# A change to a kernel

A Trainium2 kernel in raw Bass. Each change is traced through the code before it is run; then its result is given, and at the end why.

## The inputs

The reference program's inputs, by name, type and shape:

~~~text
L0_attn_X: float32 [4, 1024, 256]
L0_attn_Wq: float32 [256, 256]
L0_attn_Wk: float32 [256, 256]
L0_attn_Wv: float32 [256, 256]
L0_attn_Wo: float32 [256, 256]
L0_ffn_SU_ug: float32 [256]
L0_ffn_SU_dp: float32 [1024]
L0_ffn_Wscale_ug: float32 [2048]
L0_ffn_Wscale_dp: float32 [256]
L0_ffn_W_up: float32 [1024, 256]
L0_ffn_W_gate: float32 [1024, 256]
L0_ffn_W_down: float32 [256, 1024]
~~~

## The kernel

This version passes the check below. Parts that the changes do not touch are left out, as marked.

~~~python
import concourse.bass as bass
from concourse import mybir
from contextlib import ExitStack
F32 = mybir.dt.float32
F32R = mybir.dt.float32r
BF16 = mybir.dt.bfloat16
ALU = mybir.AluOpType
ACT = mybir.ActivationFunctionType
AX = mybir.AxisListType
P = 128
B, T, D, H, DH = (4, 1024, 256, 16, 16)
INTER = 1024
SCALE = DH ** (-0.5)
EPS = 1e-05
CH = 512
NTOK = B * T
NCHUNK = NTOK // CH
QC = T // CH
TPC = CH // P
DC = D // P
IB = INTER // P
TB = T // P
HG = 4
NG = H // HG
NU = B * NG
NPAIR = HG // 2
SLOT = 64
ROWS = 3 * DH
IMAGES = 2 * DH
VW = 2 * DH
# ... lines 31 to 33 left out
SUMS = CH * H // P
LAST = NCHUNK - 1
# ... lines 36 to 49 left out
def key_blocks(s):
    c, js = STEPS[s]
    at = 0
# ... lines 53 to 59 left out
QUARTERS = 4
# ... lines 61 to 65 left out
ORDER = (3, 4, 5, 0, 6, 1, 7, 2)
# ... lines 67 to 80 left out
for m, j in enumerate(j for k in range(NCHUNK) for place in range(PLACES) for j in jobs_in(k, place)):
# ... lines 82 to 87 left out
NR = NS // 2
NROUND = NR * (NU + 1)
ROUND_TILES = 4
steps_at = lambda z: (z // NR - 1, 2 * (z % NR)) if z >= NR else None
# ... lines 92 to 108 stand in the diff
    todo += gates_and_ups(n)
# ... lines 110 to 116 stand in the diff
jobs_at = [[] for _ in range(NROUND)]
for v in range(NU):
    jobs_at[NR * v + 2].append(('rows', v, 0))
    jobs_at[NR * v + NR].append(('rows', v, 1))
# ... lines 121 to 126 stand in the diff
for z in range(NROUND):
    budget = EARLY_COST * (z + 1) if z < NR else min(
        total, EARLY_COST * NR + (total - EARLY_COST * NR) * (z + 1 - NR) / (FFN_END - NR))
    done += cost_of(jobs_at[z])
    closed = False
    while todo and done + COST[todo[0][0]] / 2 <= budget + 1e-9 and len(jobs_at[z]) < MOST + (z < NR) + 1:
        j = todo[0]
        if closed and j[0] == 'down':
            break
        closed = closed or (j[0] == 'down' and ends_turn(j))
# ... lines 137 to 139 left out
job_round = {j: z for z in range(NROUND) for j in jobs_at[z]}
PAIR_A, PAIR_B, PAIR_C = ((0, 1), (2, 3), (4, 5))
KEPT = 6
pair_of, bank_of, before_of = ({}, {}, {})
holder = {bank: None for bank in range(7)}
def give(what, banks):
    before_of[what] = [x for m, x in enumerate(holder[b] for b in banks) if x and x not in [holder[b] for b in banks[:m]]]
    for bank in banks:
        holder[bank] = what
kept_open = False
for z in range(NROUND):
# ... lines 151 to 156 left out
    for what, banks in zip(s0 + s1[:1], (PAIR_A, PAIR_C, PAIR_A)):
        pair_of[what] = banks
    pair_of.update(zip(tiles, (PAIR_B, PAIR_B, PAIR_C, PAIR_C) if now else (PAIR_B, PAIR_C, PAIR_B, PAIR_C)))
    pair_of.update((what, PAIR_B) for what in s1[1:])
    for what in s0[:1] + tiles[:1] + s0[1:] + s1[:1] + tiles[1:3 if now else 2]:
# ... lines 162 to 164 left out
    for m, j in enumerate(jobs):
# ... lines 166 to 168 left out
        if turn_of(j) not in bank_of:
# ... lines 170 to 174 left out
            assert bank != KEPT or not kept_open
            bank_of[turn_of(j)] = bank
            give(turn_of(j), (bank,))
        if j[0] == 'down':
            kept_open = not ends_turn(j)
    if not jobs and not now:
        for what in tiles[2:]:
            give(what, pair_of[what])
# ... lines 183 to 188 stand in the diff
        give(('piece', ch, o), (bank_of['piece', ch, o],))
HID_AT = 16512
NA, NUP = (3, 2)
QK_LOADS = 8
class Shared:
    def __init__(self, nc, ctx):
        sb = lambda name, shape, dt=F32: ctx.enter_context(nc.sbuf_tensor(name, shape, dt))
        sem = lambda name: ctx.enter_context(nc.semaphore(name))
        self.raw = sb('raw', [P, 2 * IB * CH])
        self.hid_hi = nc.alloc_sbuf_tensor_at('hid_hi', [P, IB, CH], F32R, offset=HID_AT)
        self.hid_lo = nc.alloc_sbuf_tensor_at('hid_lo', [P, IB, CH], F32R, offset=HID_AT + 4 * IB * CH)
        self.ident = sb('ident', [P, P])
# ... lines 201 to 203 left out
        self.q_s = [sb('q_s0', [P, QC, NPAIR, CH], F32R)]
# ... lines 205 to 213 left out
        self.y_sb = sb('y_sb', [P, DC, CH])
        self.half_gate = sb('half_gate', [P, IB])
        self.half_both = sb('half_both', [P, IB])
        self.half_down = sb('half_down', [P, DC])
        self.rstd = sb('rstd', [P, NCHUNK, TPC])
        self.shift_x = sb('shift_x', [P, NCHUNK, TPC])
        self.qk_out = [sem(f'qk_out{i}') for i in range(2)]
        self.v_out = [sem(f'v_out{i}') for i in range(2)]
        self.qk_in = [[sem(f'qk_in{i}{h}') for h in range(QC)] for i in range(2)]
        self.gate_ok, self.up_ok, self.t_ok, self.a_ok, self.u_ok = (
            sem('gate_ok'), sem('up_ok'), sem('t_ok'), sem('a_ok'), sem('u_ok'))
        self.hid_ok, self.hh_ok, self.hl_ok, self.down_ok = (sem('hid_ok'), sem('hh_ok'), sem('hl_ok'), sem('down_ok'))
        self.ty_ok, self.y_ok = (sem('ty_ok'), sem('y_ok'))
        self.y_out = [sem(f'y_out{o}') for o in range(DC)]
def load_qk(eng, scr, q, k, v, half, done):
    b, g = divmod(v, NG)
    for which, dst, lead, tail in ((0, q, DH, 0), (1, k, 0, IMAGES)):
        for e in range(2):
            for row, n in ((SLOT * e + lead, IMAGES), (SLOT * e + tail, DH)):
                src = scr['qk'][which, b, half, 0:n, g, e, :, :]
                eng.dma_start(dst[row:row + n, half, :, :].bitcast(F32), src).then_inc(done, 16)
def ffn_features(pe, ps, sh, bank, ib, first_col, done):
    cols = slice(first_col + ib * P, first_col + (ib + 1) * P)
    terms = [(w, a, d) for d in range(DC)
             for w, a in ((sh.wug_hi, sh.xh), (sh.wug_hi, sh.xl), (sh.wug_lo, sh.xh))]
    for m, (w, a, d) in enumerate(terms):
        last = pe.matmul(ps[:, bank, :], w[:, d, cols], a[:, d, :], start=m == 0, stop=m == len(terms) - 1)
    last.then_inc(done, 1)
def ffn_down(pe, ps, sh, bank, n, o, q):
    per = IB // QUARTERS
    pe.wait_ge(sh.hl_ok, nth_hid(n, per * (q + 1)))
    cols = slice(o * P, (o + 1) * P)
# ... lines 246 to 249 left out
    last.then_inc(sh.down_ok, 1)
def gate_tanh(act, ps, sh, bank, n, ib):
# ... lines 252 to 255 left out
    act.activation(sh.a_sb[:, m % NA, :], ps[:, bank, :], ACT.Tanh, scale=sh.half_gate[:, ib:ib + 1]).then_inc(sh.t_ok, 1)
# ... lines 257 to 262 left out
def outer_tanh(act, ps, sh, bank, n, o):
    act.wait_ge(sh.down_ok, nth_down(n, o, QUARTERS - 1) + 1)
    if n:
        act.wait_ge(sh.y_out[o], 16 * n)
    act.activation(sh.y_sb[:, o, :], ps[:, bank, :], ACT.Tanh, scale=sh.half_down[:, o:o + 1]).then_inc(sh.ty_ok, 1)
def gated_part(dve, ps, sh, bank, n, ib):
    m = nth_hid(n, ib)
    dve.wait_ge(sh.t_ok, m + 1)
    dve.scalar_tensor_tensor(sh.a_sb[:, m % NA, :], sh.a_sb[:, m % NA, :], 1.0, ps[:, bank, :],
                             ALU.add, ALU.mult).then_inc(sh.a_ok, 1)
def outer_gate(dve, ps, sh, bank, n, o):
    dve.wait_ge(sh.ty_ok, DC * n + o + 1)
    dve.scalar_tensor_tensor(sh.y_sb[:, o, :], sh.y_sb[:, o, :], 1.0, ps[:, bank, :],
                             ALU.add, ALU.mult).then_inc(sh.y_ok, 1)
def hidden(pool, sh, n, ib):
# ... lines 278 to 280 left out
    pool.tensor_tensor(sh.a_sb[:, m % NA, :], sh.a_sb[:, m % NA, :], sh.u_sb[:, m % NUP, :],
                       op=ALU.mult).then_inc(sh.hid_ok, 1)
def wait_hidden(eng, sh, n, ib):
    eng.wait_ge(sh.hid_ok, nth_hid(n, ib) + 1)
    if n:
        eng.wait_ge(sh.down_ok, nth_down(n - 1, DC - 1, ib // 2) + 1)
def hidden_low(pool, sh, n, ib):
    m = nth_hid(n, ib)
    pool.wait_ge(sh.hh_ok, m + 1)
    pool.tensor_tensor(sh.hid_lo[:, ib, :], sh.a_sb[:, m % NA, :], sh.hid_hi[:, ib, :].bitcast(F32),
                       op=ALU.subtract).then_inc(sh.hl_ok, 1)
def store_gate(eng, scr, sh, n, o):
    eng.wait_ge(sh.y_ok, DC * n + o + 1)
    eng.dma_start(scr['gate'][n, o], sh.y_sb[:, o, :]).then_inc(sh.y_out[o], 16)
def first_block(nc, ps, io, scr, sh):
# ... lines 296 to 304 left out
    PART = 2 * INTER // NUG
    ctx = ExitStack()
    with ctx:
        sb = lambda name, shape, dt=F32: ctx.enter_context(nc.sbuf_tensor(name, shape, dt))
        sem = lambda name: ctx.enter_context(nc.semaphore(name))
# ... lines 310 to 322 left out
        x_sb = sb('x_sb', [P, 2, TPC, D])
# ... lines 324 to 332 left out
        small_in, d_in = (sem('small_in'), sem('wd_in'))
        table_in = [sem(f'table_in{h}') for h in range(QC)]
        scales_ok = sem('scales_ok')
        qkv_in = [sem(f'qkv_in{i}') for i in range(2)]
        ug_in = [sem(f'ug_in{i}') for i in range(2)]
        x_in = [sem(f'x_in{i}') for i in range(2)]
        ones_ok, ident_ok, ones_set = (sem('ones_ok'), sem('ident_ok'), sem('ones_set'))
# ... lines 340 to 352 left out
        def _(eng):
            def load_x(k):
                eng.dma_start(x_sb[:, k % 2], x_d[ORDER[k]]).then_inc(x_in[k % 2], 16)
            def load_ug(i):
                src = io['wug'].rearrange('(c p) n -> p c n', p=P)
                eng.dma_start(wug[:, i % 2], src[:, :, i * PART:(i + 1) * PART]).then_inc(ug_in[i % 2], 16)
            def load_table(half):
                cols = slice(half * CH, (half + 1) * CH)
                eng.dma_start(table[:, :, cols], io['table'][:, :, cols]).then_inc(table_in[half], 16)
            def store_kinds(k, which):
                b, half = divmod(ORDER[k], QC)
# ... lines 364 to 371 left out
            def store_v(k, n):
                eng.wait_ge(v_taken, 2 * k + n + 1)
                b, half = divmod(ORDER[k], QC)
# ... lines 375 to 411 left out
        def _(pool):
# ... lines 413 to 425 left out
            def fold_down(stage):
# ... lines 427 to 430 left out
                src, dst = (wd[:, i].rearrange('p (a two b) n -> p a two b n', two=2, b=step)
# ... lines 432 to 472 left out
        def _(pe):
# ... lines 474 to 494 left out
            def features(c, which):
                turn = ('QK'[which], c)
# ... lines 497 to 499 left out
                for o in range(DC):
                    cols = slice((2 * which + o) * P, (2 * which + o + 1) * P)
                    terms = [(w, a, d) for d in range(DC)
# ... lines 503 to 507 left out
            def values(c):
# ... lines 509 to 511 left out
                for n in range(2):
                    for t in range(2):
                        tok = slice((2 * n + t) * P, (2 * n + t + 1) * P)
                        terms = [(a, w, d) for d in range(DC)
# ... lines 516 to 581 left out
        def _(act):
            def normalise(c):
                act.wait_ge(x_in[c % 2], 16 * (c // 2 + 1))
                act.wait_ge(centred, c + 1)
                for t in range(TPC):
                    last = act.activation(x_sb[:, c % 2, t, :], x_sb[:, c % 2, t, :], ACT.Identity,
                                          bias=sh.shift_x[:, ORDER[c], t:t + 1],
                                          scale=sh.rstd[:, ORDER[c], t:t + 1])
# ... lines 590 to 622 left out
            src = io['wqkv'].rearrange('(c p) n -> p c n', p=P)
# ... lines 624 to 668 left out
        def _(dve):
# ... lines 670 to 682 left out
            def centre(c):
                dve.wait_ge(rstd_ok, c + 1)
                dve.scalar_tensor_tensor(sh.shift_x[:, ORDER[c], :], moments[:, c % 2, :, 0], -1.0, sh.rstd[:, ORDER[c], :],
                                         ALU.mult, ALU.mult).then_inc(centred, 1)
            def take_xl(c):
                bank = pair_at['X', c]
                dve.wait_ge(xh_ok, c + 1)
                dve.tensor_tensor(xl[c % 2][:, :, :], ps[:, bank:bank + 2, :], xh[c % 2][:, :, :].bitcast(F32),
                                  op=ALU.subtract).then_inc(xl_ok, 1)
            def turn(c, which):
                bank = pair_at['QK'[which], c]
                half = ORDER[c] % QC
                pos = slice(half * CH, (half + 1) * CH)
                dve.wait_ge(table_in[half], 16)
                dve.wait_ge(qk_ok, 2 * c + which + 1)
                if c:
                    dve.wait_ge(kind_lo_ok[which], c)
                dve.tensor_tensor(rot[which][:, 0], ps[:, bank:bank + 2, :], table[:, 0:2, pos], op=ALU.mult)
                dve.tensor_tensor(rot[which][:, 1], ps[:, bank:bank + 2, :], table[:, 1:3, pos],
                                  op=ALU.mult).then_inc(turned, 1)
            def kinds_low(c, which):
                dve.wait_ge(kind_hi_ok[which], c + 1)
                dve.tensor_tensor(kinds[which][:, 2:4, :], rot[which][:, :, 0, :], kinds[which][:, 0:2, :].bitcast(F32),
                                  op=ALU.subtract).then_inc(kind_lo_ok[which], 1)
# ... lines 707 to 713 left out
            def weights_low(i):
                bank = pair_at['W', i]
                dve.wait_ge(w_hi, i + 1)
                if i < NUG:
                    for o in range(DC):
                        cols = slice(i * PART, (i + 1) * PART)
# ... lines 720 to 728 left out
            def weights_rest(part):
                cols = slice(0, 2 * D) if part == 0 else slice(2 * D, 3 * D)
                dve.wait_ge(wq_hi, part + 1)
                dve.tensor_tensor(wqkv_lo[:, :, cols], wqkv[:, :, cols], wqkv_hi[:, :, cols].bitcast(F32),
                                  op=ALU.subtract).then_inc(wq_ok, 1)
# ... lines 734 to 746 left out
            dve.tensor_scalar_mul(su_ug_s[:, :], su_ug[:, :], float(D) ** (-0.5)).then_inc(scale_ok, 1)
# ... lines 748 to 751 left out
            dve.tensor_tensor(sh.half_both[:, :], sh.half_gate[:, :], ws_ug[:, 0:IB], op=ALU.mult).then_inc(scales_ok, 1)
# ... lines 753 to 778 left out
def second_block(nc, ps, io, scr, sh):
    x_d = io['x'].rearrange('(c t p) d -> c p t d', t=TPC, p=P)
    xt_d = io['xt'].rearrange('(o p) (c n) -> c p o n', p=P, n=CH)
    out_d = io['out'].rearrange('(o p) (c n) -> c o p n', p=P, n=CH)
    NEARLY = 2
    ctx = ExitStack()
    with ctx:
        sb = lambda name, shape, dt=F32: ctx.enter_context(nc.sbuf_tensor(name, shape, dt))
        sem = lambda name: ctx.enter_context(nc.semaphore(name))
        q_s = sh.q_s + [sb('q_s1', [P, QC, NPAIR, CH], F32R)]
# ... lines 789 to 791 left out
        wo_hi = sb('wo_hi', [P, DC, D], F32R)
        wo_lo = sb('wo_lo', [P, DC, D], F32R)
        shift = sb('shift', [HG * TPC, 2, QC, P], F32R)
        mx = sb('mx', [P, 2, 3, HG, TPC])
        mx_high = sb('mx_high', [P, 2, HG, TPC])
        probs = sb('probs', [P, 2, NPAIR, 2, CH])
        o_raw = [sb(f'o_raw{c}', [P, CH]) for c in range(QC)]
        x_sb = sb('x_ffn', [P, TPC, D])
        sums = sb('sums', [P, 2, SUMS])
        inverse = sb('inverse', [P, 2, SUMS])
        spread = sb('spread', [P, DC, CH])
        o_in = sb('o_in', [P, DC, CH])
        o_hi = sb('o_hi', [P, DC, CH], F32R)
# ... lines 805 to 814 stand in the diff
            sem('tile_ok'), sem('tile_read'), sem('high_ok'), sem('mt_ok'), sem('shift_ok'))
        scored, exp_ok, cut, pv_ok, o_taken = (
            sem('scored'), sem('exp_ok'), sem('cut'), sem('pv_ok'), sem('o_taken'))
        v_in, v_set = (sem('v_in'), sem('v_set'))
        o_out = [[sem(f'o_out{c}{i}') for i in range(2)] for c in range(QC)]
        x_in, xn_ok, xt_ok, xh_ok, xl_ok = (sem('xb_in'), sem('xbn_ok'), sem('xbt_ok'), sem('xbh_ok'), sem('xbl_ok'))
        sums_in, heads_in, spread_in, more_in, inv_out = (
            [sem(f'{name}{i}') for i in range(2)] for name in ('sums_in', 'heads_in', 'spread_in', 'more_in', 'inv_out'))
# ... lines 823 to 828 stand in the diff
        def heads_stored(eng, u, c):
            b, g = divmod(u, NG)
            eng.wait_ge(o_out[c][b % 2], 16 * (NG * (b // 2) + g + 1))
        @block.sync
        def _(eng):
            def load_unit(v, half):
                if v >= 2:
                    eng.wait_ge(scored, NPAIR * nth_step(v - 2, 6 if half == 0 else NS - 1) + NPAIR)
                load_qk(eng, scr, q_s[v % 2], k_s[v % 2], v, half, sh.qk_in[v % 2][half])
            def load_v(v):
# ... lines 839 to 841 left out
                eng.dma_start(v_raw[:, :, :], scr['v'][b, g]).then_inc(v_in, 16)
            def load_rows(v, c):
                eng.wait_ge(shift_ok, QC * v + c + 1)
                for e in range(2):
                    row = SLOT * e + ROWS
                    heads = slice(NPAIR * TPC * e, NPAIR * TPC * (e + 1))
                    eng.dma_start(q_s[v % 2][row:row + 1, c, :, :].bitcast(F32),
                                  shift[heads, v % 2, c, :].bitcast(F32)).then_inc(row_in[c][v % 2], 16)
            def store_heads(u, c):
                b, g = divmod(u, NG)
                eng.wait_ge(o_taken, QC * u + c + 1)
                eng.dma_start(scr['heads'][QC * b + c, g], o_raw[c][:, :]).then_inc(o_out[c][b % 2], 16)
            def load_x(n):
                if nth_x(n):
                    eng.wait_ge(xt_ok, DC * nth_x(n))
# ... lines 857 to 885 stand in the diff
                for o in range(DC):
                    eng.wait_ge(sh.y_out[o], 16 * (ch + 1))
# ... lines 888 to 895 stand in the diff
            load_x(NEARLY + 1)
            eng.wait_ge(ones_set, 1)
            for half in range(QC):
                load_unit(1, half)
            for z in range(NROUND):
                v, r = divmod(z, NR)
                if r == 0 and 2 <= v < NU:
                    load_unit(v, 1)
                if r == 1:
                    if v >= 2:
                        store_heads(v - 2, 1)
                    if v < NU:
# ... lines 908 to 919 stand in the diff
                    keep_inverse(at(z, 'keep'))
                if at(z, 'spread') is not None:
                    spread_inverse(at(z, 'spread'))
                if at(z, 'more') is not None:
                    load_more(at(z, 'more'))
                if at(z, 'out') is not None:
                    for o in range(DC):
                        store_out(at(z, 'out'), o)
                if r == 0 and v >= 1:
                    load_rows(v - 1, 1)
                if r == 3 and v < NU:
                    load_rows(v, 0)
                    if 2 <= v + 1 < NU:
                        load_unit(v + 1, 0)
# ... lines 934 to 949 stand in the diff
        def _(pool):
            def cut_ahead(u, s, p):
                if not diagonal(s):
                    return
# ... lines 954 to 966 left out
            def take_values(v):
# ... lines 968 to 970 left out
                pool.tensor_copy(v_ones[v % 2][:, :, :, 0:DH],
                                 v_raw[:, :, :].rearrange('p t (h d) -> p t h d', d=DH)).then_inc(v_set, 1)
            def scale_heads(ch):
                pool.wait_ge(heads_in[ch % 2], 16 * DC * (ch // 2 + 1))
                pool.wait_ge(spread_in[ch % 2], 16 * DC * (ch // 2 + 1))
                pool.tensor_tensor(heads_of(ch), heads_of(ch), spread_of(ch), op=ALU.mult).then_inc(scaled, 1)
            def low_part(ch):
                pool.wait_ge(high, ch + 1)
                pool.wait_ge(scaled, ch + 1)
# ... lines 980 to 991 stand in the diff
                if now:
                    for p in range(NPAIR):
                        cut_ahead(*now, p)
# ... lines 995 to 1000 left out
                for j in ups(z - 1):
                    hidden_low(pool, sh, *j[1:])
                if now:
# ... lines 1004 to 1021 stand in the diff
                for kind, n, m, *p in before_of[what]:
                    if kind == 'scores':
                        pe.wait_ge(exp_ok, NPAIR * nth_step(n, m) + p[0] + 1)
                    elif kind == 'tile':
                        pe.wait_ge(tile_read, nth_tile(n, m) + 1)
                    elif kind == 'turn':
                        pe.wait_ge(xl_ok, DC * nth_x(n) + m + 1)
                    elif kind == 'gate':
                        pe.wait_ge(sh.a_ok, nth_hid(n, m) + 1)
                    elif kind == 'up':
                        pe.wait_ge(sh.u_ok, nth_hid(n, m) + 1)
                    elif kind == 'down':
# ... lines 1034 to 1039 stand in the diff
                i, part, w, pairs = TILES[k]
                banks = pair_of['tile', v, k]
                q, keys = (q_s[v % 2], k_s[v % 2])
                if k in (0, LOW_TILES):
# ... lines 1044 to 1046 left out
                for n, p in enumerate(pairs):
                    for e in range(2):
                        rows = slice(SLOT * e, SLOT * e + ROWS)
# ... lines 1050 to 1052 left out
                if masked:
                    for late in range(2):
                        for e in range(2):
                            rows = slice(SLOT * e, SLOT * (e + 1))
                            cols = slice(SLOT * (e + 1 - late), SLOT * (e + 1 - late) + P)
# ... lines 1058 to 1061 left out
            def scores(u, s, p):
# ... lines 1063 to 1067 left out
                for j, col, q0, w in key_blocks(s):
                    for e in range(2):
                        rows = slice(SLOT * e, SLOT * (e + 1))
# ... lines 1071 to 1074 left out
            def weigh(u, s):
# ... lines 1076 to 1081 left out
                if js[0] == 0 and QC * u + c:
                    pe.wait_ge(o_taken, QC * u + c)
# ... lines 1084 to 1089 left out
            def rows_up(v, c):
                wait_banks(('rows', v, c))
# ... lines 1092 to 1096 left out
                pe.transpose(ps[0:TPC * HG, bank_of['rows', v, c], 0:P], m.rearrange('p h t -> p (h t)'),
                             sh.ident[:, :]).then_inc(mt_ok, 1)
            def turn_x(n, d):
                wait_banks(('turn', n, d))
                pe.wait_ge(xn_ok, nth_x(n) + 1)
                for t in range(TPC):
                    last = pe.transpose(ps[:, bank_of['turn', n, d], t * P:(t + 1) * P], x_sb[:, t, d * P:(d + 1) * P],
                                        sh.ident[:, :])
                last.then_inc(xt_ok, 1)
            def piece(ch, o):
                turn = ('piece', ch, o)
                wait_banks(turn)
                pe.wait_ge(high, ch + 1)
                pe.wait_ge(low, ch + 1)
# ... lines 1111 to 1122 stand in the diff
                    rows_up(n, m)
                elif kind == 'turn':
# ... lines 1125 to 1130 stand in the diff
                    ffn_down(pe, ps, sh, bank_of[turn_of(j)], n, m, j[3])
                else:
                    wait_banks(j)
                    if m == 0 and kind == 'gate' and nth_x(n) >= 0:
                        pe.wait_ge(xh_ok, DC * (nth_x(n) + 1))
                        pe.wait_ge(xl_ok, DC * (nth_x(n) + 1))
                    ffn_features(pe, ps, sh, bank_of[j], m, INTER if kind == 'gate' else 0,
                                 sh.gate_ok if kind == 'gate' else sh.up_ok)
            for z in range(NROUND):
# ... lines 1140 to 1155 left out
                for m, j in enumerate(jobs_at[z]):
                    if not now and m == len(jobs_at[z]) // 2:
# ... lines 1158 to 1160 left out
                if now:
                    scores(u, s + 1, 1)
                    for t in tiles[3:]:
                        max_tile(*t)
# ... lines 1165 to 1173 stand in the diff
                w = WIDTH[s]
                n = nth_step(u, s)
                act.wait_ge(scored, NPAIR * n + p + 1)
                if n >= 2:
                    act.wait_ge(pv_ok, n - 1)
                bank = pair_of['scores', u, s, p][0]
                act.activation(probs[:, n % 2, p, :, 0:w], ps[:, bank:bank + 2, 0:w], ACT.Exp,
                               scale=SCALE).then_inc(exp_ok, 1)
            def take_shift(v, c):
                act.wait_ge(mt_ok, QC * v + c + 1)
                if v >= 2:
                    act.wait_ge(row_in[c][v % 2], 32 * (v // 2))
                act.mul(shift[:, v % 2, c, :], ps[0:TPC * HG, bank_of['rows', v, c], 0:P], -1.0).then_inc(shift_ok, 1)
            def normalise(n):
                act.wait_ge(x_in, 16 * (nth_x(n) + 1))
                for t in range(TPC):
                    last = act.activation(x_sb[:, t, :], x_sb[:, t, :], ACT.Identity, bias=sh.shift_x[:, n, t:t + 1],
                                          scale=sh.rstd[:, n, t:t + 1])
                last.then_inc(xn_ok, 1)
            def take_xh(n, d):
                act.wait_ge(xt_ok, DC * nth_x(n) + d + 1)
                act.wait_ge(sh.up_ok, IB * n)
                act.copy(sh.xh[:, d, :], ps[:, bank_of['turn', n, d], :]).then_inc(xh_ok, 1)
            def hidden_high(n, ib):
                wait_hidden(act, sh, n, ib)
                act.copy(sh.hid_hi[:, ib, :], sh.a_sb[:, nth_hid(n, ib) % NA, :]).then_inc(sh.hh_ok, 1)
            def take_heads(u, c):
                act.wait_ge(pv_ok, NS * u + (C0_STEPS if c == 0 else NS))
                if u:
                    heads_stored(act, u - 1, c)
                act.copy(o_raw[c][:, :], ps[:, PV_BANK, :]).then_inc(o_taken, 1)
            def high_part(ch):
# ... lines 1206 to 1212 stand in the diff
                    take_shift(n, m)
                elif kind == 'turn':
                    take_xh(n, m)
                elif kind == 'gate':
                    gate_tanh(act, ps, sh, bank_of[j], n, m)
                elif kind == 'up':
                    take_up(act, ps, sh, bank_of[j], n, m)
                elif kind == 'down' and ends_turn(j):
                    outer_tanh(act, ps, sh, bank_of['down', n, m], n, m)
            for z in range(NROUND):
# ... lines 1223 to 1231 left out
                if at(z, 'high') is not None:
                    high_part(at(z, 'high'))
# ... lines 1234 to 1237 left out
                    exponentials(now[0], now[1] + 1, 0)
                for j in jobs_at[z]:
                    job(j)
                if now:
# ... lines 1242 to 1254 stand in the diff
                i, part, w, pairs = TILES[k]
                banks = pair_of['tile', v, k]
                kind = 0 if i < TPC else 1 + part
                if k == 0 and v >= 2:
                    dve.wait_ge(mt_ok, QC * (v - 1))
# ... lines 1260 to 1277 left out
            def take_xl(n, d):
                dve.wait_ge(xh_ok, DC * nth_x(n) + d + 1)
                dve.tensor_tensor(sh.xl[:, d, :], ps[:, bank_of['turn', n, d], :], sh.xh[:, d, :].bitcast(F32),
                                  op=ALU.subtract).then_inc(xl_ok, 1)
            def invert(ch):
# ... lines 1283 to 1296 stand in the diff
                    take_xl(n, m)
                elif kind == 'gate':
                    gated_part(dve, ps, sh, bank_of[j], n, m)
                elif kind == 'down' and ends_turn(j):
# ... lines 1301 to 1306 stand in the diff
                ahead = 3 if steps_at(z) else 2
                early = len(jobs) if steps_at(z) else len(jobs) // 2
                for t in tiles[:ahead]:
                    read_tile(*t)
                for j in jobs[:early]:
                    job(j)
                for t in tiles[ahead:]:
                    read_tile(*t)
                for j in jobs[early:]:
# ... lines 1316 to 1328 stand in the diff
        'v': nc.dram_tensor('scr_v', (B, NG, P, TB, HG * DH), F32).ap(),
        'gate': nc.dram_tensor('scr_gate', (NCHUNK, DC, P, CH), F32).ap(),
        'heads': nc.dram_tensor('scr_heads', (NCHUNK, NG, P, CH), F32).ap(),
        'inv': nc.dram_tensor('scr_inv', (NCHUNK, H, CH), F32).ap(),
    }
    with nc.psum_tensor('ps', [P, 8, CH], F32) as ps:
        with ExitStack() as ctx:
            sh = Shared(nc, ctx)
            first_block(nc, ps, io, scr, sh)
            second_block(nc, ps, io, scr, sh)
def kernel(L0_attn_X, L0_attn_Wq, L0_attn_Wk, L0_attn_Wv, L0_attn_Wo, L0_ffn_SU_ug, L0_ffn_SU_dp, L0_ffn_Wscale_ug,
# ... lines 1340 to 1368 left out
    io = {n: nc.dram_tensor('in_' + n, a.shape, mybir.dt.from_np(a.dtype), kind='ExternalInput').ap()
          for n, a in arrays.items()}
    io['out'] = nc.dram_tensor('out_t', (D, NTOK), F32, kind='ExternalOutput').ap()
# ... lines 1372 to 1374 left out
~~~

## The check

Each version is built for the chip and then run in the instruction-level simulator with its race detector on. The run must end, and the outputs must be finite and agree with the reference within bounds. A version can fail by a data race, a semaphore race, a deadlock, NaN or inf, wrong values, a read of memory that it has not written, or a refusal by the build. The simulator fills memory that was never written with NaN and refuses most reads of bytes that still belong to an earlier tile.

## Change 1, to the kernel above

~~~diff
--- before.py
+++ after.py
@@ -92,17 +92,21 @@
 tiles_at = lambda z: [(z // NR, ROUND_TILES * (z % NR) + k) for k in range(ROUND_TILES)] if z < NR * NU else []
 round_of = lambda u, s: NR * (u + 1) + s // 2
 PV_BANK = 7
-CHAIN = [{'load': 0, 'recip': 1, 'keep': 2, 'spread': 3, 'scale': 4, 'high': 5, 'low': 5, 'more': 6, 'piece': 7,
-          'sum': 7, 'out': 8},
-         {'load': 8, 'recip': 9, 'keep': 10, 'spread': 11, 'scale': 12, 'high': 13, 'low': 13, 'more': 14, 'piece': 15,
-          'sum': 15, 'out': 16}]
+CHAIN = [{'load': -3, 'recip': -2, 'keep': -1, 'spread': 0, 'scale': 1, 'high': 2, 'low': 2, 'more': 3, 'piece': 4,
+          'sum': 4, 'out': 5},
+         {'load': 5, 'recip': 6, 'keep': 7, 'spread': 8, 'scale': 9, 'high': 10, 'low': 10, 'more': 11, 'piece': 12,
+          'sum': 12, 'out': 13}]
 chain_at = {}
 for b in range(B - 1):
     for c in range(QC):
         for what, later in CHAIN[c].items():
             chain_at[round_of(NG * (b + 1), 2) + later, what] = QC * b + c
-for what, later in (('load', 3), ('recip', 3), ('keep', 4), ('spread', 4)):
+for what, later in (('load', -1), ('recip', 0), ('keep', 1), ('spread', 2), ('scale', 3), ('high', 4), ('low', 4)):
     chain_at[round_of(NU - 1, 0) + later, what] = LAST - 1
+for what, later in (('load', 2), ('recip', 3), ('keep', 4)):
+    chain_at[round_of(NU - 1, 0) + later, what] = LAST
+groups_of = lambda ch: NG - 1 if ch >= LAST - 1 else NG
+rows_of = lambda ch, o: HG * DH * min(NG // DC, groups_of(ch) - NG // DC * o)
 at = lambda z, what: chain_at.get((z, what))
 todo = []
 for n in range(2, NCHUNK):
@@ -110,7 +114,7 @@
     if n + 1 < NCHUNK:
         todo += [('turn', n + 1, d) for d in range(DC)]
     todo += downs(n)
-COST = {'turn': 0.45, 'gate': 1.4, 'up': 1.4, 'down': 1.4, 'piece': 1.4, 'rows': 0.2}
+COST = {'turn': 0.45, 'gate': 1.4, 'up': 1.4, 'down': 1.4, 'piece': 1.4, 'rows': 0.2, 'divide': 1.0}
 EARLY_COST = 5.6
 FFN_END = NROUND - 3
 MOST = 3
@@ -121,6 +125,7 @@
 for (z, what), ch in chain_at.items():
     if what == 'piece':
         jobs_at[z] += [('piece', ch, o) for o in range(DC)]
+jobs_at[round_of(NU - 1, 0) + 3].append(('divide', LAST - 1, 0))
 cost_of = lambda jobs: sum(COST[j[0]] for j in jobs)
 total = cost_of(todo) + sum(cost_of(jobs) for jobs in jobs_at)
 done = 0.0
@@ -183,6 +188,8 @@
     if now:
         for what in s1[1:] + tiles[3:]:
             give(what, pair_of[what])
+bank_of['divide', LAST, 0] = KEPT
+give(('divide', LAST, 0), (KEPT,))
 for ch in range(LAST - 1, NCHUNK):
     for o in range(DC):
         bank_of['piece', ch, o] = 2 * (ch - LAST + 1) + o
@@ -805,10 +812,24 @@
         o_lo = sb('o_lo', [P, DC, CH], F32R)
         res = sb('res', [P, DC, CH])
         wo = res[:, :, 0:D]
+        wo_end = res[:, 0, D:2 * D]
+        end_hi = sb('end_hi', [P, D], F32R)
+        end_lo = sb('end_lo', [P, D], F32R)
+        to_rows = sb('to_rows', [P, P])
+        fin_hi, fin_lo = (q_s[0][:, half, :, :] for half in range(2))
         spread_of = lambda ch: sh.u_sb[:, :, :] if ch == LAST else spread[:, :, :]
         heads_of = lambda ch: sh.a_sb[:, 0:DC, :] if ch == LAST else o_in[:, :, :]
         high_of = lambda ch: sh.hid_hi[:, 0:DC, :] if ch == LAST else o_hi[:, :, :]
         low_of = lambda ch: sh.hid_lo[:, 0:DC, :] if ch == LAST else o_lo[:, :, :]
+        rest = sh.raw[:, DC * CH:3 * DC * CH].rearrange('p (s o n) -> p s o n', s=2, o=DC)
+        gate_of = lambda ch, o: (sh.y_sb[:, o, :] if ch == LAST else rest[:, 0, o, :] if ch == LAST - 1
+                                 else spread[:, o, :])
+        x_of = lambda ch, o: (rest[:, 1, o, :] if ch == LAST
+                              else x_sb[:, 2 * o:2 * o + 2, :].rearrange('p t d -> p (t d)') if ch == LAST - 1
+                              else o_in[:, o, :])
+        res_of = lambda ch, o: spread[:, o, :] if ch == LAST else res[:, o, :]
+        parts_of = lambda ch: ([(slice(0, P), slice(0, DC))] if ch < LAST - 1
+                               else [(slice(0, rows_of(ch, o)), slice(o, o + 1)) for o in range(DC)])
         ones_set, wo_in, wo_high, wo_ok = (sem('ones1_set'), sem('wo_in'), sem('wo_high'), sem('wo_ok'))
         row_in = [[sem(f'row_in{c}{i}') for i in range(2)] for c in range(QC)]
         tile_ok, tile_read, high_ok, mt_ok, shift_ok = (
@@ -823,6 +844,9 @@
         inv_ok, scaled, high, low = (sem('inv_ok'), sem('scaled'), sem('o_high'), sem('o_low'))
         piece_ok, gated_ok, res_ok = (sem('piece_ok'), sem('gated_ok'), sem('res_ok'))
         res_out = [sem(f'res_out{o}') for o in range(DC)]
+        zero_ok, end_in, rows_ok, rest_in = (sem('zero_ok'), sem('end_in'), sem('rows_ok'), sem('rest_in'))
+        sums_ok, inverted, divided, fin_high, fin_low, last_ok = (
+            sem('sums_ok'), sem('inverted'), sem('divided'), sem('fin_high'), sem('fin_low'), sem('last_ok'))
         block = ctx.enter_context(nc.Block())
         ups = lambda z: [j for j in jobs_at[z] if j[0] == 'up'] if z >= 0 else []
         nth_x = lambda n: n - NEARLY - 1
@@ -857,29 +881,39 @@
                 eng.dma_start(x_sb[:, :, :], x_d[n]).then_inc(x_in, 16)
             def load_heads(ch):
                 b, c = divmod(ch, QC)
-                heads_stored(eng, NG * b + NG - 1, c)
-                heads = scr['heads'][ch].rearrange('g (h r) n -> g h r n', h=HG)
+                n = groups_of(ch)
+                heads_stored(eng, NG * b + n - 1, c)
+                heads = scr['heads'][ch, 0:n].rearrange('g (h r) n -> g h r n', h=HG)
                 if ch == LAST:
                     eng.wait_ge(sh.hl_ok, IB * NCHUNK)
                 elif ch:
                     eng.wait_ge(res_ok, DC * ch)
                 src = heads[:, :, DH, :].rearrange('g h (k n) -> (g h) k n', n=SUMS)
-                eng.dma_start(sums[:, ch % 2], src).then_inc(sums_in[ch % 2], 16)
+                eng.dma_start(sums[0:n * P // NG, ch % 2], src).then_inc(sums_in[ch % 2], 16)
                 for o in range(DC):
-                    src = heads[NG // DC * o:NG // DC * (o + 1), :, 0:DH, :].rearrange('g h r n -> (g h) r n')
-                    eng.dma_start(heads_of(ch)[:, o, :], src).then_inc(heads_in[ch % 2], 16)
+                    src = heads[NG // DC * o:min(NG // DC * (o + 1), n), :, 0:DH, :].rearrange('g h r n -> (g h) r n')
+                    eng.dma_start(heads_of(ch)[0:rows_of(ch, o), o, :], src).then_inc(heads_in[ch % 2], 16)
             def keep_inverse(ch):
                 eng.wait_ge(inv_ok, ch + 1)
-                eng.dma_start(scr['inv'][ch].rearrange('h (k n) -> (h k) n', n=SUMS),
-                              inverse[:, ch % 2]).then_inc(inv_out[ch % 2], 16)
+                n = groups_of(ch)
+                eng.dma_start(scr['inv'][ch, 0:HG * n].rearrange('h (k n) -> (h k) n', n=SUMS),
+                              inverse[0:n * P // NG, ch % 2]).then_inc(inv_out[ch % 2], 16)
             def spread_inverse(ch):
                 eng.wait_ge(inv_out[ch % 2], 16 * (ch // 2 + 1))
                 if ch and ch != LAST:
                     eng.wait_ge(gated_ok, DC * ch)
                 for o in range(DC):
-                    src = scr['inv'][ch, H // DC * o:H // DC * (o + 1), :].rearrange('h (one n) -> h one n', one=1)
-                    eng.dma_start(spread_of(ch)[:, o, :],
-                                  src.to_broadcast([H // DC, DH, CH])).then_inc(spread_in[ch % 2], 16)
+                    heads = rows_of(ch, o) // DH
+                    src = scr['inv'][ch, H // DC * o:H // DC * o + heads, :].rearrange('h (one n) -> h one n', one=1)
+                    eng.dma_start(spread_of(ch)[0:rows_of(ch, o), o, :],
+                                  src.to_broadcast([heads, DH, CH])).then_inc(spread_in[ch % 2], 16)
+            def load_rest():
+                eng.wait_ge(sh.down_ok, QUARTERS * DC * NCHUNK)
+                for o in range(DC):
+                    eng.wait_ge(sh.y_out[o], 16 * LAST)
+                eng.dma_start(rest[:, 0], scr['gate'][LAST - 1].rearrange('o p n -> p o n')).then_inc(rest_in, 16)
+                eng.dma_start(x_sb[:, :, :].rearrange('p (o t) d -> p o (t d)', o=DC), xt_d[LAST - 1]).then_inc(rest_in, 16)
+                eng.dma_start(rest[:, 1], xt_d[LAST]).then_inc(rest_in, 16)
             def load_more(ch):
                 eng.wait_ge(scaled, ch + 1)
                 eng.wait_ge(low, ch + 1)
@@ -888,8 +922,11 @@
                 eng.dma_start(spread_of(ch), scr['gate'][ch].rearrange('o p n -> p o n')).then_inc(more_in[ch % 2], 16)
                 eng.dma_start(heads_of(ch), xt_d[ch]).then_inc(more_in[ch % 2], 16)
             def store_out(ch, o):
-                eng.wait_ge(res_ok, DC * ch + o + 1)
-                eng.dma_start(out_d[ch, o], res[:, o, :]).then_inc(res_out[o], 16)
+                if ch == LAST:
+                    eng.wait_ge(last_ok, o + 1)
+                else:
+                    eng.wait_ge(res_ok, DC * ch + o + 1)
+                eng.dma_start(out_d[ch, o], res_of(ch, o)).then_inc(res_out[o], 16)
             for which in range(2):
                 eng.wait_ge(sh.qk_out[which], 16 * 4 * NCHUNK)
                 eng.wait_ge(sh.v_out[which], 16 * NCHUNK)
@@ -908,12 +945,19 @@
                         load_v(v)
                 if z == 1:
                     eng.dma_start(wo, io['wo'].rearrange('(c p) n -> p c n', p=P)).then_inc(wo_in, 16)
-                if r == 2 and v >= 1:
+                if z == 2:
+                    eng.wait_ge(zero_ok, 1)
+                    for h in range(HG):
+                        row = DH * (HG * (NG - 1) + h)
+                        eng.dma_start(wo_end[VW * h:VW * h + DH, :], io['wo'][row:row + DH, :]).then_inc(end_in, 16)
+                if r == 2 and 1 <= v < NU:
                     store_heads(v - 1, 0)
-                for n in range(NEARLY, NCHUNK):
+                for n in range(NEARLY, LAST):
                     for o in range(DC):
                         if z == job_round['down', n, o, QUARTERS - 1] + 1:
                             store_gate(eng, scr, sh, n, o)
+                if z == job_round['down', LAST, DC - 1, QUARTERS - 1] + 1:
+                    load_rest()
                 if at(z, 'load') is not None:
                     load_heads(at(z, 'load'))
                 if at(z, 'keep') is not None:
@@ -934,16 +978,10 @@
                 for n in range(NEARLY + 2, NCHUNK):
                     if z == job_round['turn', n - 1, DC - 1] + 1:
                         load_x(n)
-            store_heads(NU - 1, 1)
-            load_heads(LAST)
-            load_more(LAST - 1)
-            keep_inverse(LAST)
             spread_inverse(LAST)
-            for o in range(DC):
-                store_out(LAST - 1, o)
-            load_more(LAST)
-            for o in range(DC):
-                store_out(LAST, o)
+            for ch in (LAST - 1, LAST):
+                for o in range(DC):
+                    store_out(ch, o)
             for o in range(DC):
                 eng.wait_ge(res_out[o], 16 * NCHUNK)
         @block.gpsimd
@@ -980,12 +1018,19 @@
                 pool.tensor_tensor(low_of(ch), heads_of(ch), high_of(ch).bitcast(F32), op=ALU.subtract).then_inc(low, 1)
             def add_x(ch, o):
                 pool.wait_ge(gated_ok, DC * ch + o + 1)
-                pool.wait_ge(more_in[ch % 2], 32 * (ch // 2 + 1))
-                pool.tensor_tensor(res[:, o, :], res[:, o, :], heads_of(ch)[:, o, :], op=ALU.add).then_inc(res_ok, 1)
+                if ch == LAST - 1:
+                    pool.wait_ge(rest_in, 48)
+                else:
+                    pool.wait_ge(more_in[ch % 2], 32 * (ch // 2 + 1))
+                pool.tensor_tensor(res[:, o, :], res[:, o, :], x_of(ch, o), op=ALU.add).then_inc(res_ok, 1)
             pool.memset(q_s[1][:, :, :, :].bitcast(F32), 0.0)
             pool.memset(k_s[1][:, :, :, :].bitcast(F32), 1.0).then_inc(ones_set, 1)
             for i in range(2):
                 pool.memset(v_ones[i][:, :, :, :], 1.0)
+            pool.memset(wo_end, 0.0).then_inc(zero_ok, 1)
+            of_head = sh.ident[:, :].rearrange('p (h r) -> p h r', r=VW)[:, :, DH:DH + 1]
+            pool.tensor_copy(to_rows[:, :].rearrange('p (h r) -> p h r', r=VW),
+                             of_head.to_broadcast([P, HG, VW])).then_inc(rows_ok, 1)
             for z in range(NROUND):
                 v, r = divmod(z, NR)
                 now = steps_at(z)
@@ -1004,18 +1049,15 @@
                     cut_ahead(now[0], now[1] + 1, 1)
                 if r == 2 and v < NU:
                     take_values(v)
-                if at(z, 'scale') is not None:
+                if at(z, 'scale') is not None and z < round_of(NU - 1, 0):
                     scale_heads(at(z, 'scale'))
-                if at(z, 'low') is not None:
+                if at(z, 'low') is not None and z < round_of(NU - 1, 0):
                     low_part(at(z, 'low'))
                 if at(z, 'sum') is not None:
                     for o in range(DC):
                         add_x(at(z, 'sum'), o)
-            for ch in (LAST - 1, LAST):
-                scale_heads(ch)
-                low_part(ch)
-                for o in range(DC):
-                    add_x(ch, o)
+            for o in range(DC):
+                add_x(LAST - 1, o)
         @block.tensor
         def _(pe):
             def wait_banks(what):
@@ -1034,6 +1076,8 @@
                         pe.wait_ge(sh.y_ok, DC * n + m + 1)
                     elif kind == 'piece':
                         pe.wait_ge(gated_ok, DC * n + m + 1)
+                    elif kind == 'divide':
+                        pe.wait_ge(divided, n - LAST + 2)
                     else:
                         pe.wait_ge(shift_ok, QC * n + m + 1)
             def max_tile(v, k):
@@ -1111,12 +1155,31 @@
                 if ch == 0:
                     pe.wait_ge(wo_ok, 1)
                 cols = slice(o * P, (o + 1) * P)
+                whole = groups_of(ch) == NG
                 terms = [(w, a, d) for d in range(DC)
                          for w, a in ((wo_hi, high_of(ch)), (wo_lo, high_of(ch)), (wo_hi, low_of(ch)))]
                 for n, (w, a, d) in enumerate(terms):
-                    last = pe.matmul(ps[:, bank_of[turn], :], w[:, d, cols], a[:, d, :], start=n == 0,
+                    rows = slice(0, rows_of(ch, d))
+                    last = pe.matmul(ps[:, bank_of[turn], :], w[rows, d, cols], a[rows, d, :], start=n == 0,
+                                     stop=whole and n == len(terms) - 1)
+                if whole:
+                    last.then_inc(piece_ok, 1)
+            def end_piece(ch, o):
+                pe.wait_ge(fin_high, ch - LAST + 2)
+                pe.wait_ge(fin_low, ch - LAST + 2)
+                c = ch % QC
+                cols = slice(o * P, (o + 1) * P)
+                terms = ((end_hi, fin_hi), (end_lo, fin_hi), (end_hi, fin_lo))
+                for n, (w, a) in enumerate(terms):
+                    last = pe.matmul(ps[:, bank_of['piece', ch, o], :], w[:, cols], a[:, c, :], start=False,
                                      stop=n == len(terms) - 1)
                 last.then_inc(piece_ok, 1)
+            def sums_to_rows(ch):
+                wait_banks(('divide', ch, 0))
+                pe.wait_ge(o_taken, QC * (NU - 1) + ch % QC + 1)
+                pe.wait_ge(rows_ok, 1)
+                pe.matmul(ps[:, bank_of['divide', ch, 0], :], to_rows[:, :], o_raw[ch % QC][:, :], start=True,
+                          stop=True).then_inc(sums_ok, 1)
             def job(j):
                 kind, n, m = turn_of(j)
                 if kind == 'rows':
@@ -1125,6 +1188,8 @@
                     turn_x(n, m)
                 elif kind == 'piece':
                     piece(n, m)
+                elif kind == 'divide':
+                    sums_to_rows(n)
                 elif kind == 'down':
                     if j[3] == 0:
                         wait_banks(turn_of(j))
@@ -1165,9 +1230,15 @@
                 if now:
                     weigh(u, s)
             weigh(NU - 1, NS - 1)
-            for ch in (LAST - 1, LAST):
-                for o in range(DC):
-                    piece(ch, o)
+            piece(LAST - 1, 0)
+            end_piece(LAST - 1, 0)
+            sums_to_rows(LAST)
+            piece(LAST - 1, 1)
+            end_piece(LAST - 1, 1)
+            for o in range(DC):
+                piece(LAST, o)
+            for o in range(DC):
+                end_piece(LAST, o)
         @block.scalar
         def _(act):
             def exponentials(u, s, p):
@@ -1206,7 +1277,12 @@
                 act.wait_ge(scaled, ch + 1)
                 if ch == LAST:
                     act.wait_ge(sh.down_ok, QUARTERS * DC * NCHUNK)
-                act.copy(high_of(ch), heads_of(ch)).then_inc(high, 1)
+                for rows, o in parts_of(ch):
+                    last = act.copy(high_of(ch)[rows, o], heads_of(ch)[rows, o])
+                last.then_inc(high, 1)
+            def end_high(ch):
+                act.wait_ge(divided, ch - LAST + 2)
+                act.copy(fin_hi[:, ch % QC, :], o_raw[ch % QC][:, :]).then_inc(fin_high, 1)
             def job(j):
                 kind, n, m = turn_of(j)
                 if kind == 'rows':
@@ -1242,13 +1318,16 @@
                     exponentials(now[0], now[1] + 1, 1)
                 if z == 3:
                     act.wait_ge(wo_in, 16)
-                    act.copy(wo_hi[:, :, :], wo).then_inc(wo_high, 1)
+                    act.copy(wo_hi[:, :, :], wo)
+                    act.wait_ge(end_in, 16 * HG)
+                    act.copy(end_hi[:, :], wo_end).then_inc(wo_high, 1)
                 for n in range(NEARLY + 1, NCHUNK):
                     if z == job_round['turn', n, 0] - 1:
                         normalise(n)
+            end_high(LAST - 1)
             take_heads(NU - 1, 1)
-            for ch in (LAST - 1, LAST):
-                high_part(ch)
+            high_part(LAST)
+            end_high(LAST)
         @block.vector
         def _(dve):
             def read_tile(v, k):
@@ -1283,14 +1362,48 @@
                 dve.wait_ge(sums_in[ch % 2], 16 * (ch // 2 + 1))
                 if ch >= 2:
                     dve.wait_ge(inv_out[ch % 2], 16 * (ch // 2))
-                dve.reciprocal(inverse[:, ch % 2], sums[:, ch % 2]).then_inc(inv_ok, 1)
+                rows = slice(0, groups_of(ch) * P // NG)
+                dve.reciprocal(inverse[rows, ch % 2], sums[rows, ch % 2]).then_inc(inv_ok, 1)
             def gate_piece(ch, o):
                 dve.wait_ge(piece_ok, DC * ch + o + 1)
-                dve.wait_ge(more_in[ch % 2], 32 * (ch // 2 + 1))
-                if ch:
+                if ch >= LAST - 1:
+                    dve.wait_ge(rest_in, 48)
+                else:
+                    dve.wait_ge(more_in[ch % 2], 32 * (ch // 2 + 1))
+                if ch and ch < LAST:
                     dve.wait_ge(res_out[o], 16 * ch)
-                dve.scalar_tensor_tensor(res[:, o, :], ps[:, bank_of['piece', ch, o], :], sh.half_down[:, o:o + 1],
-                                         spread_of(ch)[:, o, :], ALU.mult, ALU.mult).then_inc(gated_ok, 1)
+                if ch == LAST:
+                    dve.wait_ge(sh.y_ok, DC * NCHUNK)
+                dve.scalar_tensor_tensor(res_of(ch, o), ps[:, bank_of['piece', ch, o], :], sh.half_down[:, o:o + 1],
+                                         gate_of(ch, o), ALU.mult, ALU.mult).then_inc(gated_ok, 1)
+            def add_last_x(o):
+                dve.wait_ge(gated_ok, DC * LAST + o + 1)
+                dve.tensor_tensor(res_of(LAST, o), res_of(LAST, o), x_of(LAST, o), op=ALU.add).then_inc(last_ok, 1)
+            def scale_heads(ch):
+                dve.wait_ge(heads_in[ch % 2], 16 * DC * (ch // 2 + 1))
+                dve.wait_ge(spread_in[ch % 2], 16 * DC * (ch // 2 + 1))
+                for rows, o in parts_of(ch):
+                    last = dve.tensor_tensor(heads_of(ch)[rows, o], heads_of(ch)[rows, o], spread_of(ch)[rows, o],
+                                             op=ALU.mult)
+                last.then_inc(scaled, 1)
+            def low_part(ch):
+                dve.wait_ge(high, ch + 1)
+                dve.wait_ge(scaled, ch + 1)
+                for rows, o in parts_of(ch):
+                    last = dve.tensor_tensor(low_of(ch)[rows, o], heads_of(ch)[rows, o],
+                                             high_of(ch)[rows, o].bitcast(F32), op=ALU.subtract)
+                last.then_inc(low, 1)
+            def divide(ch):
+                dve.wait_ge(sums_ok, ch - LAST + 2)
+                of_rows = ps[:, bank_of['divide', ch, 0], :]
+                dve.reciprocal(of_rows, of_rows).then_inc(inverted, 1)
+                dve.wait_ge(inverted, ch - LAST + 2)
+                dve.tensor_tensor(o_raw[ch % QC][:, :], o_raw[ch % QC][:, :], of_rows, op=ALU.mult).then_inc(divided, 1)
+            def end_low(ch):
+                dve.wait_ge(fin_high, ch - LAST + 2)
+                dve.wait_ge(divided, ch - LAST + 2)
+                dve.tensor_tensor(fin_lo[:, ch % QC, :], o_raw[ch % QC][:, :], fin_hi[:, ch % QC, :].bitcast(F32),
+                                  op=ALU.subtract).then_inc(fin_low, 1)
             def job(j):
                 kind, n, m = turn_of(j)
                 if kind == 'turn':
@@ -1301,6 +1414,8 @@
                     outer_gate(dve, ps, sh, bank_of['down', n, m], n, m)
                 elif kind == 'piece':
                     gate_piece(n, m)
+                elif kind == 'divide':
+                    divide(n)
             for z in range(NROUND):
                 tiles = tiles_at(z)
                 jobs = jobs_at[z]
@@ -1316,13 +1431,25 @@
                     job(j)
                 if z == 3:
                     dve.wait_ge(wo_high, 1)
-                    dve.tensor_tensor(wo_lo[:, :, :], wo, wo_hi[:, :, :].bitcast(F32), op=ALU.subtract).then_inc(wo_ok, 1)
+                    dve.tensor_tensor(wo_lo[:, :, :], wo, wo_hi[:, :, :].bitcast(F32), op=ALU.subtract)
+                    dve.tensor_tensor(end_lo[:, :], wo_end, end_hi[:, :].bitcast(F32), op=ALU.subtract).then_inc(wo_ok, 1)
                 if at(z, 'recip') is not None:
                     invert(at(z, 'recip'))
-            invert(LAST)
-            for ch in (LAST - 1, LAST):
-                for o in range(DC):
-                    gate_piece(ch, o)
+                if z >= round_of(NU - 1, 0):
+                    if at(z, 'scale') is not None:
+                        scale_heads(at(z, 'scale'))
+                    if at(z, 'low') is not None:
+                        low_part(at(z, 'low'))
+            end_low(LAST - 1)
+            scale_heads(LAST)
+            gate_piece(LAST - 1, 0)
+            divide(LAST)
+            low_part(LAST)
+            gate_piece(LAST - 1, 1)
+            end_low(LAST)
+            for o in range(DC):
+                gate_piece(LAST, o)
+                add_last_x(o)
 def build(nc, io):
     scr = {
         'qk': nc.dram_tensor('scr_qk', (2, B, QC, IMAGES, NG, 2, NPAIR, CH), F32).ap(),
~~~

### Trace

1. Hunks in order.
- `CHAIN`: chains start earlier; chunk 6 (`LAST - 1`) runs inside the last unit, chunk 7 up to `keep`; `groups_of`, `rows_of` are new.
- `COST`, `jobs_at`, `bank_of`: a `divide` job for chunk 6, and one for chunk 7 in bank `KEPT`=6 after the loop.
- Buffers: `wo_end` in `res`, `end_hi`, `end_lo`, `to_rows`, `fin_hi`/`fin_lo` in `q_s[0]`, `rest` in `sh.raw`, and selectors.
- Semaphores: `zero_ok`, `end_in`, `rows_ok`, `rest_in`, `sums_ok`, `inverted`, `divided`, `fin_high`, `fin_low`, `last_ok`.
- Sync: three-group loads, `load_rest`, no store of unit 15's heads or gate 7.
- Pool: memset, `to_rows`, late scale/low removed.
- PE: split pieces, `end_piece`, `sums_to_rows`.
- ACT: `end_hi`, `end_high`. DVE: scale, low, divide, `end_low`, last add.

2. Numbers. `NS` is in an omitted line; the widths (three steps for c=0, seven for c=1, consistent with the step 6 in `load_unit`) suggest NS=10, NR=5, NROUND=85. `round_of(15, 0)` is then 80. Chunk 6: load 79, recip 80, keep 81, spread 82, scale 83, high/low 84. Chunk 7: load 82, recip 83, keep 84.

3. Are the heads stored before each load? Chunk 0 loads at 26-3=23; `store_heads(3,0)` is issued at v=4, r=2, round 22. Chunk 1 loads at 31; its store is at 26. Chunk 6 needs units 12 to 14, half 0: unit 14 is stored at 77. Chunk 7 needs `store_heads(14,1)`, issued at z=81 (v=16, r=1), before 82. The count is `16 * (4*1 + 2 + 1)` = 112: four stores from b=1 and three from b=3. It closes. `take_heads(15, c)` waits on unit 14 too, so removing unit 15's stores leaves no waiter unmet.

4. Does a chain overlap its predecessor's buffers? `load_heads(1)` at 31 waits `res_ok` 2, from the sum at 30. `load_heads(6)` at 79 waits 12, from chunk 5's sum at 66+12=78; the stores at 79 follow it and nothing in the wait needs them. Gate 5 is wanted by `load_more` at 77. FFN work for chunks 2 to 7 is about 207 units, 28 of them early, so chunk 5 ends near round 52. No stall cycle appears.

5. Shapes for three groups: sums take 12 heads × 8 × 64, into `sums[0:96]`. `rows_of(6,0)`=128, `rows_of(6,1)`=64·min(2,1)=64. Heads o=1 reads group 2 only, 64 rows. The inverse rows are 96; the spread for o=1 is 4 heads × 16. `parts_of` and `w[rows, d, cols]` stop at row 64, so stale rows 64:128 of `o_in` or `hid_hi` are never read. All start at partition 0.

6. `scaled` and `low` now have two incrementers. Could a wait be met by the wrong one? Pool does chunks 0 to 5 (chunk 5: rounds 75, 76, both below 80), DVE does 6 and 7. DVE's chunk 6 needs `heads_in`, whose load waited on Pool's `res_ok` 12, after its scale and low. The increments are ordered.

7. `wo_end`: `res[:, 0, 256:512]` is disjoint from `wo` (0:256). Pool's memset gives `zero_ok`; sync waits on it, then loads four 16-row slices at rows 32h from `wo` rows 192+16h. ACT waits the full `16 * HG`=64. `end_lo` follows `wo_high`. Chunk 0's pieces wait `wo_ok`, so `res` is overwritten only afterwards. `wo_ok` sits on the second DVE subtraction and `wo_high` on the second ACT copy; the Trainium skill's PSUM page gives those queues as strict FIFO, and the earlier instruction precedes the incrementing one on its own engine.

8. `to_rows[p, 32h+r]` = `ident[p, 32h+16]`, so the matmul copies each head's sum row to its 32 rows. Rows 16 to 31 of `o_raw` become sum/sum=1 and meet zero rows of `wo_end`. Values are right and finite. `rows_ok` orders the Pool copy. Both matmul operands are plain F32, N=512, one bank.

9. `divide`: is the in-place PSUM reciprocal legal? It is a 4-byte write. The multiply has one PSUM input and one SBUF input, which the Trainium skill's PSUM page permits (at most one tensor input from PSUM). `inverted` orders the same-engine read. PE's read of `o_raw` ends before `sums_ok`, hence before DVE overwrites it. Counts: 1 for chunk 6, 2 for chunk 7. The bank is handed on through `divided` in `wait_banks`. How bank 6 or another is picked for chunk 6 is in omitted lines.

10. `fin_hi`, `fin_lo` overlay `q_s[0]`; who still reads it? Unit 14 is the last even unit, scored by round 79. `end_high(6)` waits `divided` 1, which follows a PE instruction at round 83, and MATMULs complete in program order by the same page. Loads into `q_s[0]` were waited for by PE before those scores or in them. Indices `c`=0,1 cover the [P, 2, 512] halves.

11. `rest` is `raw[1024:3072]`. Does it collide with chunk 7's `hid_hi[:, 0:2]`? If `raw` begins at `HID_AT`, its 32768 bytes equal `hid_hi` plus `hid_lo`; then `rest` is `hid_hi` blocks 2 to 5 and chunk 7 uses blocks 0 and 1. `load_rest` waits all `down_ok`=64, so PE has finished with them. If `raw` lay elsewhere there would be no overlap either. `x_sb` was last read by `turn_x(7)`, before those downs.

12. Is `load_rest` ever issued? It needs the last down's round at most 83. The budget reaches `total` at z=81, and `total` includes the divide not yet done, so the queue ends by about 81 unless the per-round cap binds. `y_out` 112 equals seven stored gates. `rest_in` has three DMAs and every waiter asks 48.

13. `load_heads(7)` at 82 writes `a_sb` after `hl_ok` 64, the final Pool reader. `sums[:, 1]` was read by `invert(5)`, covered by sync's earlier `res_ok` 12. `spread_inverse(7)` writes `u_sb` later on the same sync stream.

14. Tail deadlock? ACT `end_high(6)` → DVE `end_low(6)` → PE `end_piece(6,0)` → DVE `gate_piece(6,0)`, `piece_ok` 13. ACT `take_heads(15,1)` → PE `sums_to_rows(7)` → DVE `divide(7)`, while ACT `high_part(7)` needs `scale_heads(7)`, issued earlier on DVE, and `down_ok` 64. `low_part(7)` then `gate_piece(6,1)` (14), `end_low(7)` needs ACT `end_high(7)`, which needs `divided` 2, already given. PE pieces 7 need `high`/`low` 8; `piece_ok` reaches 16. No cycle.

15. PSUM groups: pieces 6 use banks 0 and 1, pieces 7 banks 2 and 3, divide 7 bank 6, PV bank 7. The two open groups of chunk 7 are in different banks, so no `first_mm` clears another's bits. `end_piece` with `start=False` continues its own bank.

16. Output ends: `res_of(7)` is `spread`; its last reader `scale_heads(6)` was waited for through `scaled`. `gate_piece(7)` waits `y_ok` 16 for `y_sb`, no longer stored or rewritten. `add_last_x` waits `gated_ok`; `store_out` waits `last_ok`. `res_out` reaches 128. New SBUF is 2.5 KiB; the total cannot be formed from the printed lines.

17. No fault was found. The riskiest new access is `rest` over `hid_hi`; `eng.wait_ge(sh.down_ok, QUARTERS * DC * NCHUNK)` closes it. The residue is the hidden bank choice for the `divide` job, the moved pieces, and space. The forecast is a pass.

Verdict before the run: it passes the check (chance of passing: 84 in 100).

### Result

The version failed with a data race.

~~~text
RaceCondition: Single-core race (core 0)
WRITE(res) without proper synchronization with prior op READ(kinds1) that updates qk_out1 to 480, but this WRITE only waited on qk_out1 >= 448. The prior op is SDMA packets on HWDGE queue of SP (qSPDynamicHW) engines 0,1,2,3,4,5,6,7,8,9,10,11,12,13,14,15 (#111 on engine 0).
Prior Instruction I-225 :  SP DMACopy out=[dt.float32@scr_qk_set+2686976:[[512, 128], [1, 512]]] in=[dt.float32@kinds1_set+512:[[2048, 128], [1, 512]]] queue=qSPDynamicHW mode=Copy oob_is_err=True cce_op=AluOpType.bypass single_packet=False ant_dge_precooked=True  update:S[qk_out1]+=16
Current Instruction I-2679 :  PL Memset out=[dt.float32@res_set+256:[[1024, 128], [1, 256]]] mode=Const constant=0  update:S[zero_ok]++1
~~~

## Trying a fix

The write is Pool's new `pool.memset(wo_end, 0.0)`, which covers the second half of row 0 of `res`. The prior op is a first-block store that still reads `kinds1`, so `res` reuses those bytes. Its completion brings `qk_out1` to 480, the 30th increment of 16. Pool is ordered only after 448, or 28 stores. All 16 * 4 * NCHUNK = 512 are awaited in the second block by sync, which orders its own loads but not Pool's opening instructions. Step 7 checked only `wo` and later uses. Pool must itself see the stores finished. The full total is needed, since other stores share the semaphore. Waiting before the memset for `v_out` too also covers the `to_rows` copy; `end_hi` and `end_lo` follow `end_in`.

~~~diff
--- before.py
+++ after.py
@@ -1028,4 +1028,7 @@
             for i in range(2):
                 pool.memset(v_ones[i][:, :, :, :], 1.0)
+            for which in range(2):
+                pool.wait_ge(sh.qk_out[which], 16 * 4 * NCHUNK)
+                pool.wait_ge(sh.v_out[which], 16 * NCHUNK)
             pool.memset(wo_end, 0.0).then_inc(zero_ok, 1)
             of_head = sh.ident[:, :].rearrange('p (h r) -> p h r', r=VW)[:, :, DH:DH + 1]
~~~

Pool now waits for the same four totals that sync already reaches, so each count is attainable and no store depends on Pool's later work. The memset and the `to_rows` copy then follow every first-block store of kinds and values. `ones_set` is still given before the waits, so sync's wait for it is not held by them. No space is added. The risk left is a later fault that this early stop hid, in the reused buffers or the tail. Chance of passing: 81 in 100.

The patched version passed the check.

The run confirms that with the added waits Pool's memset no longer races with the first-block stores; the patched version was not run on a chip. The full wait on `qk_out[1]` cures the reported pair; the wait on `qk_out[0]` was not tested apart from it. The allocation of `kinds1` and the wait that ordered Pool after 448 stand in left-out lines, so the overlap and that count rest on the message. The `v_out` waits add order that the message does not ask for, and were not tested alone; that `to_rows` needs them was a guess at placement not printed. Pool's later opening work can no longer overlap those stores.

## Why change 1 failed

Before a compute engine writes bytes that an earlier DMA reads, it must be ordered after that DMA's reads of them; the Trainium skill's DMA page gives the completion semaphore as the ordering that a kernel author has. Before the change the first printed write of `res` was `wo`'s DMA at `z == 1`, which SP issues after its own waits.

A chip could be harmed: nothing holds Pool for these last stores, so zeros could enter `scr_qk` in place of K rows. Whether timing makes this happen is not run.

The trace in hindsight. Step 7 went wrong: "`wo_end`: `res[:, 0, 256:512]` is disjoint from `wo` (0:256). Pool's memset gives `zero_ok`". It followed the bytes forward from the memset and never asked who used them before it.

The printed code gave the cue. `first_block` allocates inside its own `with ctx:`, which closes before `second_block` allocates `res`, so the space can be reused. Of the second block's streams, only sync is printed with `eng.wait_ge(sh.qk_out[which], 16 * 4 * NCHUNK)` at its start. Step 7 should have compared the new writer's engine with that one.

Step 3's count of 112 and step 14's tail stand. Step 17's forecast of a pass is false: "No fault was found" rests on that gap, and the riskiest new access was the memset of `wo_end`, not `rest` over `hid_hi`.

To carry over. When a change gives a buffer allocated in space freed by an earlier block a new first writer, check that the writing engine is ordered, by its own wait or through another stream's signal, after the earlier block's last accesses to those bytes, DMA reads included; a wait on the SP stream alone does not hold Pool.
